# A change to a kernel

A Trainium2 kernel in Tile. Each change is traced through the code before it is run; then its result is given, and at the end why.

## The kernel

This version passes the check below. Parts that the changes do not touch are left out, as marked.

~~~python
import math
from contextlib import ExitStack
import concourse.bass as bass
import concourse.tile as tile
from concourse import mybir
from concourse.bass import ds
from concourse.masks import make_identity
from concourse._compat import with_exitstack
F32 = mybir.dt.float32
BF16 = mybir.dt.bfloat16
I32 = mybir.dt.int32
AF = mybir.ActivationFunctionType
# ... lines 13 to 16 left out
P = 128
KS = 19
NO_NODE = 1 << 20
MASKED = -1.0e30
FLOOR = -1.0e29
EPS = 1e-5
SLOPE = 0.2
# ... lines 24 to 32 stand in the diff
BITS = 6
OWN = 1024
def rows_bcast(src: bass.AP, n: int) -> bass.AP:
    return bass.AP(tensor=src.tensor, offset=src.offset, ap=[[0, P], [1, n]])
def node_ranges(n: int, mean: float) -> list[tuple[int, int]]:
    wander = math.sqrt(mean - 1.0) / mean**1.5
    out = []
    for k in range(n):
# ... lines 41 to 43 left out
        out.append((max(lo, 0) if k else 0, min(hi, P)))
    out[-1] = (out[-1][0], P if out[-1][1] > P // 2 else P // 2)
    return out
def general_path(
# ... lines 48 to 51 left out
    dst: bass.AP,
# ... lines 53 to 55 left out
    bias: bass.AP,
# ... lines 57 to 63 left out
):
    nc = tc.nc
    N, D = x.shape
    E = src.shape[0]
    L, R = w_rel.shape[0], w_rel.shape[1]
    KH = D // P
    NT = -(-N // P)
    BP = -(-E // (P * KS))
    EP = BP * KS
    NB = P * BP
    HX = D + 1
    groups = [list(range(g, min(g + 4, NT))) for g in range(0, NT, 4)]
    def rows(t: int) -> int:
        return min(P, N - t * P)
    consts = ctx.enter_context(tc.tile_pool(name="consts", bufs=1))
    dram = ctx.enter_context(tc.tile_pool(name="dram", bufs=1, space=DRAM))
# ... lines 80 to 85 left out
    eps = consts.tile([P, 1], F32)
    nc.vector.memset(eps, EPS)
    etab = dram.tile([NB + P, 3 * KS], I32)
    xr = dram.tile([N, R * D], F32)
# ... lines 90 to 92 left out
    first = consts.tile([1, NT], I32)
    span_i = consts.tile([1, 1], I32)
    with tc.tile_pool(name="prep", bufs=1) as prep, \
            tc.tile_pool(name="prep_ps", bufs=1, space=PSUM) as prep_ps:
# ... lines 97 to 131 left out
        for t_, base, step, n, mult in ((begins, 0, P, NT, 0), (ends, P, P, NT, 0),
                                        (up, 1, 1, BP, BP), (down, NB, -1, BP, -BP)):
# ... lines 134 to 164 left out
    def windows(body):
        nc.vector.tensor_copy(first, first0)
        with tc.For_i(0, span, P):
            with tc.tile_pool(name="ewp", bufs=4) as ewp:
                for t in range(NT):
                    at = nc.sync.value_load(first[0:1, t:t + 1], min_val=0, max_val=NB)
# ... lines 171 to 183 left out
    def load_x(pool, ts: list[int]):
        xt = pool.tile([P, 4, D], F32, name="xt")
# ... lines 186 to 194 left out
    def normalized(pool, xt: bass.AP, n: int):
        mv = pool.tile([P, 4, 2], F32, name="mv")
# ... lines 197 to 200 left out
        rstd = pool.tile([P, 4], F32, name="rstd")
# ... lines 202 to 215 left out
    with tc.tile_pool(name="weights", bufs=2) as wp:
        def load_weights(l: int):
# ... lines 218 to 223 left out
            bb = wp.tile([P, D], F32, name="bb")
            nc.sync.dma_start(bb, rows_bcast(bias[l], D))
            return wr, wo, bb
        def transform(pool, ps_pool, t: int, ht: bass.AP, weights):
            wr, wo, bb = weights
# ... lines 229 to 240 left out
            po = ps_pool.tile([P, D], F32, name="po", bufs=2)
# ... lines 242 to 245 left out
        with tc.tile_pool(name="tw", bufs=3) as tw, \
                tc.tile_pool(name="tps", bufs=2, space=PSUM) as tps:
            for ts in groups:
                xt = load_x(tw, ts)
# ... lines 250 to 252 left out
        for l in range(L):
            if l + 1 < L:
                weights = load_weights(l + 1)
            with tc.tile_pool(name="sw", bufs=2) as sw, \
                    tc.tile_pool(name="sps", bufs=2, space=PSUM) as sps:
# ... lines 258 to 270 left out
            if l + 1 < L:
                with tc.tile_pool(name="tw", bufs=3) as tw, \
                        tc.tile_pool(name="tps", bufs=2, space=PSUM) as tps:
# ... lines 274 to 281 left out
    for to, of in ((bv_s, bv), (wq_s, wq), (wk_s, wk)):
# ... lines 283 to 285 left out
    for to, of in ((bq_s, bq), (bk_s, bk)):
# ... lines 287 to 294 left out
    with tc.tile_pool(name="hw", bufs=3) as hw, \
            tc.tile_pool(name="hps", bufs=2, space=PSUM) as hps:
        for ts in groups:
            xt = load_x(hw, ts)
# ... lines 299 to 318 left out
    with tc.tile_pool(name="aw", bufs=2) as aw, \
            tc.tile_pool(name="aps", bufs=2, space=PSUM) as aps:
        chunks = [list(range(g, min(g + 4, KS))) for g in range(0, KS, 4)]
        def attend(t: int, ew, local):
# ... lines 323 to 352 left out
            po = aps.tile([P, D], F32, name="po")
            for js in chunks:
# ... lines 355 to 358 left out
                if js[0] % 8:
                    nc.scalar.copy(ex[:, :len(js), :], pe[:, :len(js), :])
                else:
                    nc.vector.tensor_copy(ex[:, :len(js), :], pe[:, :len(js), :])
                for i, j in enumerate(js):
                    nc.tensor.matmul(po, ex[:, i, :], rows_e[:, j, :D],
                                     start=(j == 0), stop=(j == KS - 1))
            v = val[:, t, :]
            nc.vector.scalar_tensor_tensor(v, v, corr, po, op0=ALU.mult, op1=ALU.add)
        windows(attend)
    nc.vector.tensor_scalar_max(s_n, s_n, 1e-30)
    nc.vector.reciprocal(s_n, s_n)
    for ts in groups:
        for t in ts:
            nc.vector.scalar_tensor_tensor(val[:, t, :], val[:, t, :], s_n[:, t:t + 1],
                                           acc[:, t, :], op0=ALU.mult, op1=ALU.add)
# ... lines 375 to 382 left out
def kernel_body(
# ... lines 384 to 387 left out
    dst: bass.AP,
# ... lines 389 to 391 left out
    bias: bass.AP,
# ... lines 393 to 399 left out
):
    nc = tc.nc
    N, D = x.shape
    E = src.shape[0]
    L, R = w_rel.shape[0], w_rel.shape[1]
# ... lines 405 to 412 stand in the diff
    NB = -(-NC // PB)
    NW = -(-(NC - LAST) // CW) + 1
    NLONG = NC - LAST - (NW - 1) * (CW - 1)
    NS = NW - 1 - NLONG
    runs = [(0, NLONG, 0, CW), (NLONG, NS, NLONG * CW, CW - 1), (NW - 1, 1, NC - LAST, LAST)]
    sizes = [k for _, n, _, k in runs for _ in range(n)]
    first_c = [sum(sizes[:t]) for t in range(NW)]
    ranges = {k: node_ranges(k, NC * P / N) for k in (CW, CW - 1, LAST)}
    spans = {k: ranges[k][-1][1] for k in ranges}
    SEG = R * P
    WMAX = R * max(b - a for n in ranges for a, b in ranges[n])
    groups = [list(range(g, min(g + 4, NT))) for g in range(0, NT, 4)]
    def rows(t: int) -> int:
        return min(P, N - t * P)
    keep = ctx.enter_context(tc.tile_pool(name="keep", bufs=1))
    dram = ctx.enter_context(tc.tile_pool(name="tables", bufs=1, space=DRAM))
# ... lines 429 to 433 left out
    eps = keep.tile([P, 1], F32)
    nc.vector.memset(eps, EPS)
    tab = [dram.tile([N + P, 3 * D], BF16, name=f"tab{i}") for i in range(L)]
    hx = dram.tile([N + P, HX], F32, name="hx")
    xa = dram.tile([N + P, D], F32, name="xa")
    src_t = keep.tile([P, NC], I32)
    seg = keep.tile([P, NC], F32)
    seg_p = keep.tile([P, NW], F32)
    loc = keep.tile([P, NC], F32)
    loc_p = keep.tile([P, NW], F32)
    own = keep.tile([P, NC], BF16)
    lane = keep.tile([P, 1], F32)
    base = keep.tile([1, NW], F32)
    base_i = keep.tile([1, NW], I32)
# ... lines 448 to 450 left out
    def by_window(a: bass.AP):
        return [(slice(w, w + n), a[:, c:c + n * k].rearrange("p (t k) -> p t k", k=k), k)
                for w, n, c, k in runs]
    def in_front(a: bass.AP):
        for w, n, c, k in runs:
            i = 0 if w else 1
            yield (slice(w + i, w + n), a[:, c - 1 + i * k:c + (n - 1) * k:k])
    first = ctx.enter_context(ExitStack())
    nw = first.enter_context(tc.tile_pool(name="nw", bufs=3))
    with tc.tile_pool(name="prep", bufs=1) as prep, \
            tc.tile_pool(name="prep_ps", bufs=1, space=PSUM) as prep_ps:
        WL = WIDE + 2
        LB = NG // GP
        def load_edges(name: str, a: bass.AP, front: int, fill: int, eng):
            s = prep.tile([PB, NB, WL], I32, name=name)
# ... lines 466 to 472 stand in the diff
                b = 0
# ... lines 474 to 495 stand in the diff
        col = prep.tile([PB, 8], F32)
        nc.gpsimd.iota(lane, pattern=[[0, 1]], base=0, channel_multiplier=1,
                       allow_small_or_imprecise_dtypes=True)
        place, t0 = col[:, 0:1], col[:, 1:2]
        nc.vector.tensor_copy(place, lane[:PB])
        for h in range(1, GP):
            nc.vector.tensor_scalar(t0, lane[:PB], h * GK - 0.5, -float(GK), op0=ALU.is_ge,
# ... lines 503 to 506 left out
        not_last = prep.tile([PB, 1], I32)
        nc.vector.tensor_scalar(not_last, place, GK - 1.5, -1.0, op0=ALU.is_le, op1=ALU.mult)
        is_last = col[:, 2:3]
        nc.vector.tensor_single_scalar(is_last, place, GK - 1.5, op=ALU.is_ge)
        off = col[:, 3:4]
        nc.vector.tensor_scalar(off, place, float(STEP - P), float(-LEAD - OWN), op0=ALU.mult,
                                op1=ALU.add)
        low = prep.tile([PB, NB], I32)
        nc.vector.tensor_scalar(low, first_d, off, None, op0=ALU.add)
        dif = prep.tile([PB, NB, WIDE + 1], I32)
        nc.vector.tensor_tensor(dif, dst_r[:, :, 1:], dst_r[:, :, :WIDE + 1], ALU.subtract)
        ahead = prep.tile([PB, NB, WIDE], I32)
        nc.vector.tensor_tensor(ahead, dst_r[:, :, :WIDE],
                                low.unsqueeze(2).to_broadcast([PB, NB, WIDE]), ALU.subtract)
        tag = prep.tile([PB, NB, WIDE], I32)
        nc.vector.scalar_tensor_tensor(tag, ahead, 8.0, typ_r[:, :, :WIDE], op0=ALU.mult,
                                       op1=ALU.add)
        nxt = prep.tile([PB, NB, WIDE], I32)
        nc.vector.scalar_tensor_tensor(nxt, typ_r[:, :, 1:WIDE + 1], 1.0, dif[:, :, 1:],
                                       op0=ALU.add, op1=ALU.mult)
        nc.vector.scalar_tensor_tensor(tag, nxt, 512.0, tag, op0=ALU.mult, op1=ALU.add)
        word = [prep.tile([PB, NB, WIDE], I32, name=f"word{i}") for i in range(2)]
        nc.vector.scalar_tensor_tensor(word[0], src_r[:, :, :WIDE], 14, tag,
                                       op0=ALU.logical_shift_left, op1=ALU.bitwise_or)
        some = prep.tile([PB, NB, WIDE], I32)
        nc.vector.tensor_scalar(some, dif[:, :, :WIDE], 0.0, -1.0, op0=ALU.is_equal,
# ... lines 533 to 539 stand in the diff
        nc.vector.tensor_scalar(some[:, LB, :], dst_r[:, LB, :WIDE], float(N), -1.0,
                                op0=ALU.is_lt, op1=ALU.mult)
        nc.vector.tensor_tensor(word[0][:, LB, :], word[0][:, LB, :], some[:, LB, :],
                                ALU.bitwise_and)
        with tc.tile_pool(name="moves", bufs=1, space=PSUM) as mps:
            n = WIDE
            for k in range(BITS):
                a, z = word[k % 2], word[(k + 1) % 2]
                m = mps.tile([PB, NB, WIDE + 1], I32, name="m")
# ... lines 549 to 556 left out
        done = word[BITS % 2][:, :, :P]
        parts_f = {}
        for name, shift, mask in (("src", 14, (1 << 13) - 1), ("at", 0, (OWN + 63) * 8),
                                  ("rel", 0, 7), ("own", 9, 15)):
            i_ = prep.tile([PB, NB, P], I32, name=f"{name}_i")
            nc.vector.tensor_scalar(i_, done, shift, mask, op0=ALU.logical_shift_right,
                                    op1=ALU.bitwise_and)
            f = prep.tile([PB, NB, P], F32, name=f"{name}_f")
            nc.scalar.copy(f, i_)
            parts_f[name] = f
        def turned(name: str):
            for b in range(0, NB, 4):
                pt = prep_ps.tile([P, 4 * PB], F32, name="turn", bufs=3)
                c0, c1 = b * PB, min((b + 4) * PB, NC)
                for i in range(b, min(b + 4, NB)):
# ... lines 572 to 574 left out
                yield pt[:, :c1 - c0], slice(c0, c1)
        for pt, cs in turned("src"):
            nc.vector.tensor_copy(src_t[:, cs], pt)
        low_f = prep.tile([PB, NB], F32)
        nc.vector.tensor_scalar_mul(low_f, low, float(R))
        diag = prep.tile([PB, NB, PB], F32)
        nc.vector.tensor_tensor(
            diag[:PB], ident[:PB, :PB].unsqueeze(1).to_broadcast([PB, NB, PB]),
            low_f[:PB].unsqueeze(2).to_broadcast([PB, NB, PB]), ALU.mult)
# ... lines 584 to 594 left out
        for pt, cs in turned("at"):
            nc.vector.tensor_tensor(dst_t[:, cs], pt, low_b[:, cs], ALU.add)
        for pt, cs in turned("rel"):
            nc.vector.tensor_tensor(seg_t[:, cs], pt, dst_t[:, cs], ALU.add)
        for pt, cs in turned("own"):
            nc.scalar.copy(own[:, cs], pt)
        front = prep.tile([1, NW], F32)
        nc.vector.memset(front[:, 0:1], -1.0)
        for at, view, k in by_window(dst_t):
            nc.vector.tensor_scalar_mul(base[:, at], view[0:1, :, 0], 1.0 / R)
        for at, view in in_front(dst_t):
            nc.vector.tensor_scalar_mul(front[:, at], view[0:1, :], 1.0 / R)
        nc.vector.tensor_copy(base_i, base)
        b_ps = prep_ps.tile([P, NW], F32)
        nc.tensor.matmul(b_ps, ones[0:1], base, start=True, stop=True)
        base_b = prep.tile([P, NW], F32)
        nc.vector.tensor_copy(base_b, b_ps)
        seg_b = prep.tile([P, NW], F32)
        nc.vector.tensor_scalar_mul(seg_b, b_ps, float(R))
# ... lines 614 to 616 left out
        for n in ranges:
# ... lines 618 to 620 left out
            for k, (lo, hi) in enumerate(ranges[n]):
                nc.gpsimd.memset(lows[n][:, k:k + 1], float(R * lo))
                nc.gpsimd.memset(lows_n[n][:, k:k + 1], float(lo))
                nc.gpsimd.memset(wides[n][:, k:k + 1], float(R * (hi - lo)))
        over = prep.tile([P, NC], F32)
        for (at, l_v, n), (_, d_v, _), (_, sg_v, _), (_, st_v, _), (_, o_v, _) in zip(
                by_window(loc), by_window(dst_t), by_window(seg), by_window(seg_t),
                by_window(over)):
            shape = [P, at.stop - at.start, n]
            nc.vector.scalar_tensor_tensor(
                l_v, d_v, 1.0 / R, base_b[:, at].unsqueeze(2).to_broadcast(shape),
                op0=ALU.mult, op1=ALU.subtract)
            nc.vector.tensor_tensor(sg_v, st_v, seg_b[:, at].unsqueeze(2).to_broadcast(shape),
                                    ALU.subtract)
            nc.vector.tensor_tensor(sg_v, sg_v, lows[n].unsqueeze(1).to_broadcast(shape),
                                    ALU.subtract)
            nc.vector.tensor_tensor(o_v, sg_v, wides[n].unsqueeze(1).to_broadcast(shape),
                                    ALU.subtract)
        nc.vector.memset(loc_p[:, 0:1], -1.0)
        nc.vector.memset(seg_p[:, 0:1], -1.0)
        for at, view in in_front(dst_t):
            nc.vector.scalar_tensor_tensor(loc_p[:, at], view, 1.0 / R, base_b[:, at],
                                           op0=ALU.mult, op1=ALU.subtract)
        for at, view in in_front(seg_t):
# ... lines 645 to 651 stand in the diff
            nc.vector.tensor_reduce(v, a, AX.X if len(a.shape) == 2 else AX.XY, ALU.max)
            nc.vector.tensor_scalar_add(v, v, -(most + 0.5))
        def at_least(a: bass.AP, least: float):
            v = next(vs)
# ... lines 656 to 677 stand in the diff
                nc.vector.tensor_scalar(t_[:rows_, bs], ahead[:rows_, bs, end], -1.0,
                                        float(OWN + end - (P - 1)), op0=ALU.mult, op1=ALU.add)
                nc.vector.tensor_scalar(t_[:rows_, bs], t_[:rows_, bs], is_last[:rows_], None,
                                        op0=ALU.mult)
                at_most(t_[:rows_, bs], 0.0)
        if REST:
            at_most(first_d[:, LB:LB + 1], float(N - (REST - KR * P)))
        row = prep.tile([1, NW], F32)
        nc.vector.tensor_sub(row, front, base)
        at_most(row, -1.0)
        row = prep.tile([1, NW], F32)
        nc.vector.tensor_sub(row[:, :NW - 1], base[:, 1:], base[:, :NW - 1])
        at_most(row[:, :NW - 1], float(P))
        at_most(base[:, 0:1], 0.0)
        at_most(base[:, NW - 2:NW - 1], float(N - P))
        at_most(base[:, NW - 1:NW], float(N - 1))
        at_least(base[:, NW - 1:NW], float(N - spans[LAST]))
        bad = prep.tile([P, 1], F32)
        nc.vector.tensor_reduce(bad, viol, AX.X, ALU.max)
# ... lines 697 to 699 left out
        nc.vector.tensor_reduce(bad_m, bad_ps[0:1, :], AX.X, ALU.max)
        bad_f = prep.tile([1, 1], F32)
        nc.vector.tensor_single_scalar(bad_f, bad_m, 0.0, op=ALU.is_ge)
        nc.vector.tensor_copy(bad_i, bad_f)
        lane_w = prep.tile([P, 1], F32)
        nc.vector.tensor_add(lane_w, lane, base_b[:, NW - 1:NW])
# ... lines 706 to 726 stand in the diff
    zero_f = nw.tile([P, HX], F32, bufs=1)
    nc.gpsimd.memset(zero_f, 0.0)
    nc.scalar.dma_start(hx[N:N + P, :], zero_f)
    for ts in groups:
        n = len(ts)
        xt = nw.tile([P, 4, D], F32, name="xt", bufs=6)
        whole = rows(ts[-1]) == P
        if whole:
            nc.sync.dma_start(
                xt[:, :n, :],
                x[ts[0] * P:(ts[-1] + 1) * P, :].rearrange("(t p) d -> p t d", p=P))
        else:
# ... lines 739 to 745 stand in the diff
        for i in range(n):
            nc.scalar.activation(xt[:, i, :], xt[:, i, :], AF.Relu, bias=shift[:, i:i + 1],
                                 scale=rstd[:, i:i + 1])
        hml = nw.tile([P, 4, 3, D], BF16, name="hml")
        nc.scalar.copy(hml[:, :n, 0, :], xt[:, :n, :])
        nc.vector.tensor_sub(xt[:, :n, :], xt[:, :n, :], hml[:, :n, 0, :])
        nc.scalar.copy(hml[:, :n, 1, :], xt[:, :n, :])
        nc.vector.tensor_sub(hml[:, :n, 2, :], xt[:, :n, :], hml[:, :n, 1, :])
        if whole:
            r0, r1 = ts[0] * P, (ts[-1] + 1) * P
            nc.sync.dma_start(tab[0][r0:r1, :].rearrange("(t p) w -> p t w", p=P),
                              hml[:, :n].rearrange("p t s d -> p t (s d)"))
        else:
            for i, t in enumerate(ts):
                nc.sync.dma_start(tab[0][t * P:t * P + rows(t), :],
                                  hml[:rows(t), i].rearrange("p s d -> p (s d)"))
    first.close()
    def ordered_path():
# ... lines 764 to 767 left out
        k_n = cst.tile([P, NW], F32)
        loops = cst.tile([P, NW, P], BF16)
        wv_s = cst.tile([P, KH, D], F32)
        bv_s = cst.tile([P, D], F32)
        bs = path.enter_context(tc.tile_pool(name="bs", bufs=3))
        def gather(to: bass.AP, table: bass.AP, index: bass.AP):
            nc.gpsimd.indirect_dma_start(
                out=to, out_offset=None, in_=table[:N, :],
                in_offset=bass.IndirectOffsetOnAxis(ap=index, axis=0))
        def at_base(t: int, after: bass.AP):
            first = bs.tile([1, 1], I32, name="first")
            nc.vector.scalar_tensor_tensor(first, after[0:1, 0:1], 0.0, base[:, t:t + 1],
                                           op0=ALU.mult, op1=ALU.add)
            return nc.sync.value_load(first[0:1, 0:1], min_val=0,
                                      max_val=N - P if t < NW - 1 else N - 1)
        with ExitStack() as s:
            s.enter_context(tc.manual_schedule())
            wp = s.enter_context(tc.tile_pool(name="weights", bufs=1))
            mp = s.enter_context(tc.tile_pool(name="msgs", bufs=26))
            raw = s.enter_context(tc.tile_pool(name="raw", bufs=1))
            op = s.enter_context(tc.tile_pool(name="hots", bufs=2))
            xp = s.enter_context(tc.tile_pool(name="owns", bufs=1))
            ap_ = s.enter_context(tc.tile_pool(name="aggs", bufs=2))
            rp = s.enter_context(tc.tile_pool(name="rows", bufs=1))
            one = s.enter_context(tc.tile_pool(name="ones", bufs=1))
# ... lines 793 to 799 stand in the diff
                              one.tile([P, 1], F32, name=f"b{name}"),
                              one.tile([P, D], F32, name=f"u{name}"),
                              one.tile([P, 1], F32, name=f"c{name}")])
            ones_p = one.tile([P, P], F32)
            nc.vector.memset(ones_p, 1.0)
            ident_b = one.tile([P, P], BF16)
            nc.vector.tensor_copy(ident_b, ident)
            def load_weights(l: int):
                wr = wp.tile([P, KH, R, D], F32, name="wr")
# ... lines 809 to 813 left out
                bb = wp.tile([P, D], F32, name="bb")
                nc.scalar.dma_start(bb, rows_bcast(bias[l], D))
                return wr, wo, bb
            def load_head():
                nc.scalar.dma_start(wv_s, wv.rearrange("(k p) e -> p k e", p=P))
                nc.scalar.dma_start(bv_s, rows_bcast(bv, D))
                for (w, b, _, _), w_of, b_of in zip(heads, (wq, wk), (bq, bk)):
                    nc.scalar.dma_start(w, rows_bcast(w_of, D))
                    nc.scalar.dma_start(b, rows_bcast(b_of, 1))
            def turn_heads():
                for w, b, u, c in heads:
                    scr = rp.tile([P, D], F32, name="scr")
                    col = rp.tile([P, KH], F32, name="col")
                    diag = rp.tile([P, KH, P], F32, name="x_t", bufs=2)
                    pt = ops.tile([P, KH, P], F32, name="pt")
                    for h in range(KH):
                        nc.vector.scalar_tensor_tensor(
                            scr, wv_s[:, h, :], 1.0, w, op0=ALU.mult, op1=ALU.mult,
                            accum_out=col[:, h:h + 1])
# ... lines 833 to 836 left out
                    nc.scalar.copy(u, pt.rearrange("p h f -> p (h f)"))
                    nc.vector.scalar_tensor_tensor(scr, bv_s, 1.0, w, op0=ALU.mult, op1=ALU.mult,
                                                   accum_out=c)
                    nc.vector.tensor_add(c, c, b)
            raw_k = [n // 2 for n in sizes]
            raws = []
            for t in range(NW):
                c = first_c[t] + raw_k[t]
# ... lines 845 to 852 stand in the diff
                nc.scalar.activation(msg[:, 0, :], v, AF.Relu)
                yield
                nc.vector.scalar_tensor_tensor(v, v, 0.0, msg[:, 0, :], op0=ALU.max,
                                               op1=ALU.subtract)
                nc.scalar.copy(msg[:, 1, :], v)
                yield
                nc.vector.tensor_sub(msg[:, 2, :], v, msg[:, 1, :])
                yield
            def count_loops(t: int):
                n = sizes[t]
                c0 = first_c[t]
                width = max(hi - lo for lo, hi in ranges[n])
                rel = op.tile([P, CW], F32, name="rel")
                nc.vector.tensor_sub(rel[:, :n], loc[:, c0:c0 + n], lows_n[n])
                hot = op.tile([P, CW, WMAX // R], BF16, name="hot_n")
                nc.vector.tensor_tensor(
                    hot[:, :n, :width], up[:, :width].unsqueeze(1).to_broadcast([P, n, width]),
                    rel[:, :n].unsqueeze(2).to_broadcast([P, n, width]), ALU.is_equal)
                yield
                pl = ops.tile([P, P], F32, name="pl")
                for k, (lo, hi) in enumerate(ranges[n]):
                    nc.tensor.matmul(pl[:, lo:hi], own[:, c0 + k:c0 + k + 1].to_broadcast([P, P]),
                                     hot[:, k, :hi - lo], start=(k == 0), stop=(k == n - 1),
                                     skip_group_check=True)
                    if k % 2:
                        yield
                nc.scalar.copy(loops[:, t, :spans[n]], pl[:, :spans[n]])
                yield
            def own_rows(t: int, xt: bass.AP):
                m = spans[sizes[t]]
                x_t = rp.tile([P, KH, P], F32, name="x_t", bufs=2)
                by = xp.tile([P, KH, R, P], F32, name="by")
                pt = ops.tile([P, KH, P], F32, name="pt")
                for k in range(KH):
                    for i in range(3):
                        nc.tensor.matmul(pt[:, k, :m], xt[:m, i, k * P:(k + 1) * P],
                                         ident_b[:m, :m], start=(k == 0 and i == 0),
                                         stop=(k == KH - 1 and i == 2), skip_group_check=True)
                nc.scalar.copy(x_t[:, :, :m], pt[:, :, :m])
                yield x_t, by
                for r in range(R):
                    nc.vector.scalar_tensor_tensor(
                        by[:, :, r, :m], loops[:, t, :m].unsqueeze(1).to_broadcast([P, KH, m]),
                        float(r + 1), x_t[:, :, :m], op0=ALU.is_equal, op1=ALU.mult)
                    if r % 2:
                        yield x_t, by
            def evacuate(banks, half: int, ag: bass.AP, by: bass.AP):
                for h in range(KH):
                    ns = slice(half * (P // 2), (half + 1) * (P // 2))
                    nc.vector.tensor_tensor(
                        ag[:, h, :, ns], banks[half][h].rearrange("p (n r) -> p r n", r=R),
                        by[:, h, :, ns], ALU.add)
            def finish(l: int, at, x_t: bass.AP, x0, ag: bass.AP, weights, t: int):
# ... lines 906 to 916 stand in the diff
                for i in range(parts):
                    upto = len(todo) * (i + 1) // parts
                    for r, h in todo[done:upto]:
                        if r < R:
                            nc.tensor.matmul(po[:m], ag[:, h, r, :m], wr[:, h, r, :],
                                             start=(r == 0 and h == 0), stop=False,
                                             skip_group_check=True)
                        else:
                            nc.tensor.matmul(po[:m], x_t[:, h, :m], wo[:, h, :], start=False,
# ... lines 926 to 951 stand in the diff
                for c, (_, _, u, off) in enumerate(heads):
                    nc.vector.scalar_tensor_tensor(scr[:m], row[:m, :D], 1.0, u[:m], op0=ALU.mult,
                                                   op1=ALU.mult, accum_out=qk[:m, c:c + 1])
                    to = k_n[:m, t:t + 1] if c else row[:m, D:HX]
# ... lines 956 to 962 stand in the diff
            for l in range(L):
                weights = load_weights(l)
                if l == L - 1:
                    load_head()
                hots: list[tuple[bass.AP, bass.AP | None]] = []
                def make_hots():
                    i = len(hots)
                    t, k = order[i]
                    n = min(2, sizes[t] - k)
                    hot_p = None
                    if k == 0 and t > 0:
                        hot_p = op.tile([P, R], BF16, name="hot_p", bufs=3)
                        nc.vector.tensor_scalar(hot_p, up[:, :R], seg_p[:, t:t + 1], None,
                                                op0=ALU.is_equal)
                    width = R * max(hi - lo for lo, hi in ranges[sizes[t]][k:k + n])
                    pair = op.tile([P, 2, WMAX], BF16, name="hots", bufs=5)
                    nc.vector.tensor_tensor(
                        pair[:, :n, :width], up[:, :width].unsqueeze(1).to_broadcast([P, n, width]),
                        seg[:, i:i + n].unsqueeze(2).to_broadcast([P, n, width]), ALU.is_equal)
                    for j in range(n):
                        hots.append((pair[:, j, :], hot_p if j == 0 else None))
                while len(hots) < AHEAD:
# ... lines 985 to 1006 stand in the diff
                        begun = [False, False]
                        ag = ap_.tile([P, KH, R, P], F32, name="ag")
                    for b in halves:
                        if banks[b] is None:
                            banks[b] = [gps.tile([P, SEG // 2], F32, name="bank")
                                        for _ in range(KH)]
                    def add(msg, hot, lo: int, hi: int):
                        cuts = [(max(lo, b * SEG // 2), min(hi, (b + 1) * SEG // 2), b)
                                for b in range(2)]
                        cuts = [c for c in cuts if c[0] < c[1]]
                        for h in range(KH):
                            for s_ in range(3):
                                w = msg[:, s_, h * P:(h + 1) * P]
                                for a, z, b in cuts:
                                    nc.tensor.matmul(
                                        banks[b][h][:, a - b * SEG // 2:z - b * SEG // 2], w,
                                        hot[:, a - lo:z - lo],
                                        start=(not begun[b] and s_ == 0), stop=False,
# ... lines 1025 to 1036 stand in the diff
                        msg = mp.tile([P, 3, D], BF16, name="msg")
                        gather(msg.rearrange("p s d -> p (s d)"), tab[l], src_t[:, i:i + 1])
                    if len(hots) < min(i + AHEAD, len(order)):
                        make_hots()
                    hot, hot_p = hots[i]
                    if hot_p is not None:
# ... lines 1043 to 1064 stand in the diff
        with ExitStack() as s:
            mp = s.enter_context(tc.tile_pool(name="heads", bufs=48))
            ep = s.enter_context(tc.tile_pool(name="edges", bufs=6))
            cp = s.enter_context(tc.tile_pool(name="logits", bufs=2))
            rp = s.enter_context(tc.tile_pool(name="rows2", bufs=2))
            aps = s.enter_context(tc.tile_pool(name="aps", bufs=1, space=PSUM))
            NE = CW + 2
            ahead = None
            for t in range(NW):
                n, m = sizes[t], spans[sizes[t]]
                refs = [] if ahead is None else [(ahead, loc_p[:, t:t + 1])]
                for k in range(n):
# ... lines 1077 to 1079 left out
                    refs.append((msg, loc[:, c:c + 1]))
                ahead = refs[-1][0]
                mine = rp.tile([P, HX], F32, name="mine")
                refs.append((mine, lane))
                chunks = [list(range(g, min(g + 4, len(refs)))) for g in range(0, len(refs), 4)]
                sm = rp.tile([P, 8], F32, name="sm")
# ... lines 1086 to 1089 left out
                tops = rp.tile([P, 4], F32, name="tops")
                for g, js in enumerate(chunks):
                    pq = aps.tile([P, 4, P], F32, name="pq", bufs=3)
                    for i, j in enumerate(js):
                        other = ep.tile([P, P], F32, name="other")
                        nc.vector.tensor_scalar(other[:, :m], up[:, :m], refs[j][1], None,
                                                op0=ALU.not_equal)
                        if j == 0:
                            at = at_base(t, other)
                            xt = rp.tile([P, D], F32, name="xt")
                            nc.sync.dma_start(xt[:m], xa[ds(at, m), :])
                            nc.vector.tensor_add(xt[:m], xt[:m], bv_s[:m])
                            nc.sync.dma_start(mine, hx[ds(at, P), :])
                        qm = ep.tile([P, P], F32, name="qm")
                        nc.scalar.activation(qm[:, :m], other[:, :m], AF.Identity, scale=MASKED,
                                             bias=refs[j][0][:, D:HX])
# ... lines 1106 to 1108 left out
                    nc.scalar.activation(to, flat, AF.Identity, scale=SLOPE, bias=k2)
                    nc.vector.tensor_reduce(tops[:m, g:g + 1], flat, AX.X, ALU.max)
                    nc.vector.scalar_tensor_tensor(to, flat, k1, to, op0=ALU.add, op1=ALU.max)
# ... lines 1112 to 1114 left out
                nc.vector.tensor_scalar(m2, top, SLOPE, k2, op0=ALU.mult, op1=ALU.add)
# ... lines 1116 to 1138 left out
                po = aps.tile([P, D], F32, name="po")
# ... lines 1140 to 1163 left out
def kernel(**inputs):
# ... lines 1165 to 1171 left out
    for name in _INS:
# ... lines 1173 to 1176 left out
        args.append(nc.dram_tensor(f"in_{name}_dram", a.shape, _mybir.dt.from_np(a.dtype),
# ... lines 1178 to 1184 left out
~~~

## The check

Each version is built for the chip and then run in the instruction-level simulator with its race detector on. The run must end, and the outputs must be finite and agree with the reference within bounds. A version can fail by a data race, a semaphore race, a deadlock, NaN or inf, wrong values, a read of memory that it has not written, or a refusal by the build. The simulator fills memory that was never written with NaN and refuses most reads of bytes that still belong to an earlier tile. Tile gives a tile its slot at its first write; tiles of one tag take their slots in the order in which the code first writes them, while other ready work may be reordered; a deadlock over slots is found when the kernel is built.

## Change 1, to the kernel above

~~~diff
--- before.py
+++ after.py
@@ -24,9 +24,9 @@
 CW = 14
 LAST = 5
 SPREAD = 4.25
-GR = 36
-GK = 34
-GP = 3
+GE = 4336
+GK = 32
+GP = 4
 STEP = 135
 LEAD = 4
 WIDE = 191
@@ -405,8 +405,8 @@
     KH = D // P
     HX = D + 1
     NT = -(-N // P)
-    NG = E // (GR * P)
-    REST = E - NG * GR * P
+    NG = E // GE
+    REST = E - NG * GE
     KR = -(-math.ceil(REST * (1 - N / E) + 4) // P) if REST else 0
     NC = NG * GK + KR
     PB = GP * GK
@@ -466,7 +466,7 @@
             nc.vector.memset(s[:, 0, :LEAD], front)
             nc.vector.memset(s[:, LB, :], fill)
             def load(to: bass.AP, g: int, i: int, dims):
-                at = a.offset + g * GR * P + i * STEP - LEAD
+                at = a.offset + g * GE + i * STEP - LEAD
                 eng.dma_start(to, bass.AP(tensor=a.tensor, offset=at, ap=dims))
             for h in range(GP):
                 nb = (NG - h + GP - 1) // GP
@@ -474,22 +474,25 @@
                 if h == 0:
                     eng.dma_start(s[0:1, 0, LEAD:], bass.AP(
                         tensor=a.tensor, offset=a.offset, ap=[[0, 1], [1, WL - LEAD]]))
-                    load(s[1:GK, 0, :], 0, 1, [[STEP, GK - 1], [1, WL]])
+                    for i, j in ((1, GK // 2), (GK // 2, GK)):
+                        load(s[i:j, 0, :], 0, i, [[STEP, j - i], [1, WL]])
                     b = 1
                 load(s[h * GK:(h + 1) * GK, b:nb, :], b * GP + h, 0,
-                     [[STEP, GK], [GP * GR * P, nb - b], [1, WL]])
-            for i in range(KR):
-                p = NG % GP * GK + i
+                     [[STEP, GK], [GP * GE, nb - b], [1, WL]])
+            p = NG % GP * GK
+            whole = min(KR, (REST + LEAD - WL) // STEP + 1)
+            load(s[p:p + whole, LB, :], NG, 0, [[STEP, whole], [1, WL]])
+            for i in range(whole, KR):
                 n = min(WL, REST - i * STEP + LEAD)
-                load(s[p:p + 1, LB, :n], NG, i, [[0, 1], [1, n]])
+                load(s[p + i:p + i + 1, LB, :n], NG, i, [[0, 1], [1, n]])
             return s
         first_d = prep.tile([PB, NB], I32)
         nc.vector.memset(first_d, 0)
         for h in range(GP):
             nb = (NG + (1 if REST else 0) - h + GP - 1) // GP
             nc.sync.dma_start(first_d[h * GK:(h + 1) * GK, :nb], bass.AP(
-                tensor=dst.tensor, offset=dst.offset + h * GR * P,
-                ap=[[0, GK], [GP * GR * P, nb], [1, 1]]))
+                tensor=dst.tensor, offset=dst.offset + h * GE,
+                ap=[[0, GK], [GP * GE, nb], [1, 1]]))
         dst_r = load_edges("dst_r", dst, -1, N, nc.sync)
         typ_r = load_edges("typ_r", edge_type, 0, 0, nc.scalar)
         src_r = load_edges("src_r", src, -1, N, nc.scalar)
@@ -533,7 +536,7 @@
                                 op1=ALU.mult)
         nc.vector.tensor_tensor(word[0], word[0], some, ALU.bitwise_and)
         for part, m in ((slice(0, LEAD), not_first),
-                        (slice(GR * P - (GK - 1) * STEP + LEAD, WIDE), not_last)):
+                        (slice(GE - (GK - 1) * STEP + LEAD, WIDE), not_last)):
             w_ = word[0][:, :, part]
             nc.vector.tensor_tensor(w_, w_, m.unsqueeze(2).to_broadcast(
                 [PB, NB, part.stop - part.start]), ALU.bitwise_and)
@@ -645,7 +648,9 @@
             nc.vector.tensor_tensor(seg_p[:, at], view, seg_b[:, at], ALU.subtract)
         viol = prep.tile([P, 20], F32)
         nc.vector.memset(viol, -1.0)
-        vs = iter(range(20))
+        counts = viol[:PB, 17:20]
+        vs = iter(range(17))
+        ns = iter(range(3))
         def at_most(a: bass.AP, most: float):
             v = next(vs)
             v = viol[:a.shape[0], v:v + 1]
@@ -656,22 +661,26 @@
             v = viol[:a.shape[0], v:v + 1]
             nc.vector.tensor_reduce(v, a, AX.X if len(a.shape) == 2 else AX.XY, ALU.min)
             nc.vector.tensor_scalar(v, v, -1.0, least - 0.5, op0=ALU.mult, op1=ALU.add)
+        def count_of():
+            i = next(ns)
+            return counts[:, i:i + 1]
         at_most(over, -1.0)
         scr = prep.tile([P, NC], F32)
         nc.vector.scalar_tensor_tensor(scr, seg, float(-4 * OWN), seg, op0=ALU.is_gt, op1=ALU.mult)
         at_least(scr, 0.0)
         wide = prep.tile([PB, NB, WIDE], F32)
-        at_least(dif[:PB], 0.0)
-        nc.vector.tensor_tensor(wide[:PB], src_r[:PB, :, :WIDE], dst_r[:PB, :, :WIDE],
-                                ALU.is_equal)
-        nc.vector.tensor_tensor(wide[:PB], dif[:PB, :, :WIDE], wide[:PB], ALU.subtract)
-        at_most(wide[:PB], 0.0)
-        nc.vector.tensor_tensor(wide[:PB], dif[:PB, :, :WIDE], dif[:PB, :, 1:], ALU.add)
-        at_most(wide[:PB], 1.0)
+        least = prep.tile([PB, NB, WIDE + 1], F32)
+        nc.scalar.activation(least, dif, AF.Relu, scale=-1.0, accum_out=count_of())
+        nc.vector.tensor_tensor(wide, src_r[:, :, :WIDE], dst_r[:, :, :WIDE], ALU.not_equal)
+        nc.vector.scalar_tensor_tensor(wide, wide, 1.0, dif[:, :, :WIDE], op0=ALU.mult,
+                                       op1=ALU.mult, accum_out=count_of())
+        nc.vector.scalar_tensor_tensor(wide, dif[:, :, :WIDE], 1.0, dif[:, :, 1:], op0=ALU.mult,
+                                       op1=ALU.mult, accum_out=count_of())
+        nc.vector.tensor_scalar_add(counts, counts, -0.5)
         for rows_, bs in ((PB, slice(0, LB)), (NG % GP * GK + KR, slice(LB, LB + 1))):
             at_least(ahead[:rows_, bs, 0], float(OWN))
             at_most(ahead[:rows_, bs, WIDE - 1], float(OWN + (1 << BITS) - 1))
-        end = GR * P - 1 - (GK - 1) * STEP + LEAD
+        end = GE - 1 - (GK - 1) * STEP + LEAD
         for rows_, bs in ((PB, slice(0, LB)), (NG % GP * GK, slice(LB, LB + 1))):
             if rows_:
                 t_ = prep.tile([PB, NB], F32, name="t_", bufs=2)
@@ -706,21 +715,15 @@
         nc.vector.tensor_copy(last_i, lane_w)
         nc.vector.tensor_scalar_min(lane_w, lane_w, float(N - 1))
         nc.vector.tensor_copy(last_c, lane_w)
-    def split(hml: bass.AP, v: bass.AP, work: bass.AP, first: str):
-        nc.scalar.activation(hml[:, 0, :], v, AF.Relu if first == "relu" else AF.Copy)
-        nc.vector.scalar_tensor_tensor(work, v, 0.0, hml[:, 0, :], op0=ALU.max, op1=ALU.subtract)
-        nc.scalar.copy(hml[:, 1, :], work)
-        nc.vector.tensor_sub(hml[:, 2, :], work, hml[:, 1, :])
-    def statistics(pool, xt: bass.AP, n: int, m: int = P):
+    def moments(pool, xt: bass.AP, n: int, m: int = P):
         mv = pool.tile([P, 4, 2], F32, name="mv")
         for i in range(n):
             st = pool.tile([P, 6], F32, name="st")
             nc.vector.bn_stats(st[:m], xt[:m, i, :])
             nc.vector.bn_aggr(mv[:m, i, :], st[:m])
-        rstd = pool.tile([P, 4], F32, name="rstd")
-        nc.scalar.activation(rstd[:m, :n], mv[:m, :n, 1], AF.Sqrt, bias=eps[:m])
-        nc.vector.reciprocal(rstd[:m, :n], rstd[:m, :n])
-        return mv, rstd
+        std = pool.tile([P, 4], F32, name="std")
+        nc.scalar.activation(std[:m, :n], mv[:m, :n, 1], AF.Sqrt, bias=eps[:m])
+        return mv, std
     zero = nw.tile([P, 3 * D], BF16, bufs=1)
     nc.gpsimd.memset(zero, 0.0)
     nc.scalar.dma_start(tab[0][N:N + P, :], zero)
@@ -739,7 +742,8 @@
             nc.vector.memset(xt[:, n - 1, :], 0.0)
             for i, t in enumerate(ts):
                 nc.sync.dma_start(xt[:rows(t), i, :], x[t * P:t * P + rows(t), :])
-        mv, rstd = statistics(nw, xt, n)
+        mv, rstd = moments(nw, xt, n)
+        nc.vector.reciprocal(rstd[:, :n], rstd[:, :n])
         shift = nw.tile([P, 4], F32, name="shift")
         nc.vector.scalar_tensor_tensor(shift[:, :n], mv[:, :n, 0], -1.0, rstd[:, :n],
                                        op0=ALU.mult, op1=ALU.mult)
@@ -793,7 +797,8 @@
             gps = s.enter_context(tc.tile_pool(name="gps", bufs=4, space=PSUM))
             ops = s.enter_context(tc.tile_pool(name="ops", bufs=1, space=PSUM))
             AHEAD = 5
-            STEPS = CW - 1
+            FROM, UPTO = 2, CW - 3
+            STEPS = UPTO + 3
             heads = []
             for name in ("q", "k"):
                 heads.append([one.tile([P, D], F32, name=f"w{name}"),
@@ -845,8 +850,10 @@
                 raws.append(raw.tile([P, 1, D], F32, name=f"raw{t}"))
                 gather(raws[t][:, 0, :], x, src_t[:, c:c + 1])
             def norm_split(msg: bass.AP, xr: bass.AP):
-                mv, rstd = statistics(rp, xr, 1)
+                mv, std = moments(rp, xr, 1)
                 yield
+                nc.vector.reciprocal(std[:, :1], std[:, :1])
+                rstd = std
                 v = xr[:, 0, :]
                 nc.vector.tensor_scalar(v, v, mv[:, 0, 0:1], rstd[:, 0:1], op0=ALU.subtract,
                                         op1=ALU.mult)
@@ -906,11 +913,12 @@
                 wr, wo, bb = weights
                 m = spans[sizes[t]]
                 last = l + 1 == L
-                yield
-                parts = STEPS - (4 if last else 2)
                 if last and x0 is None:
                     x0 = rp.tile([P, D], F32, name="x0")
                     nc.sync.dma_start(x0, x[ds(at, P), :])
+                for _ in range(FROM):
+                    yield
+                parts = UPTO - FROM
                 todo = [(r, h) for r in range(R) for h in range(KH)] + [(R, h) for h in range(KH)]
                 po = ops.tile([P, D], F32, name="po")
                 done = 0
@@ -926,26 +934,33 @@
                                              stop=(h == KH - 1), skip_group_check=True)
                     done = upto
                     yield
-                nc.vector.tensor_add(po[:m], po[:m], bb[:m])
+                v = rp.tile([P, D], F32, name="v")
+                nc.vector.tensor_add(v[:m], po[:m], bb[:m])
                 if not last:
                     hml = rp.tile([P, 3, D], BF16, name="hml")
-                    split(hml[:m], po[:m], po[:m], "relu")
+                    nc.scalar.activation(hml[:m, 0, :], v[:m], AF.Relu)
+                    yield
+                    nc.vector.scalar_tensor_tensor(v[:m], v[:m], 0.0, hml[:m, 0, :], op0=ALU.max,
+                                                   op1=ALU.subtract)
+                    nc.scalar.copy(hml[:m, 1, :], v[:m])
+                    yield
+                    nc.vector.tensor_sub(hml[:m, 2, :], v[:m], hml[:m, 1, :])
                     nc.sync.dma_start(tab[l + 1][ds(at, m), :],
                                       hml[:m].rearrange("p s d -> p (s d)"))
-                    yield
                     return
                 x1 = rp.tile([P, 1, D], F32, name="x1")
-                nc.vector.scalar_tensor_tensor(x1[:m, 0, :], po[:m], 0.0, x0[:m], op0=ALU.max,
+                nc.vector.scalar_tensor_tensor(x1[:m, 0, :], v[:m], 0.0, x0[:m], op0=ALU.max,
                                                op1=ALU.add)
+                mv, rstd = moments(rp, x1, 1, m)
+                nc.sync.dma_start(xa[ds(at, m), :], x1[:m, 0, :])
                 yield
-                mv, rstd = statistics(rp, x1, 1, m)
+                nc.vector.reciprocal(rstd[:m, :1], rstd[:m, :1])
                 shift = rp.tile([P, 1], F32, name="shift")
                 nc.vector.scalar_tensor_tensor(shift[:m], mv[:m, 0, 0:1], -1.0, rstd[:m, 0:1],
                                                op0=ALU.mult, op1=ALU.mult)
                 row = rp.tile([P, HX], F32, name="row")
                 nc.scalar.activation(row[:m, :D], x1[:m, 0, :], AF.Relu, bias=shift[:m],
                                      scale=rstd[:m, 0:1])
-                nc.sync.dma_start(xa[ds(at, m), :], x1[:m, 0, :])
                 yield
                 scr = rp.tile([P, D], F32, name="scr")
                 qk = rp.tile([P, 2], F32, name="qk")
@@ -956,7 +971,6 @@
                     nc.vector.tensor_add(to, qk[:m, c:c + 1], off[:m])
                     if c == 0:
                         nc.sync.dma_start(hx[ds(at, m), :], row[:m])
-                yield
             order = [(t, k) for t in range(NW) for k in range(sizes[t])]
             for _ in count_loops(0):
                 pass
@@ -985,22 +999,29 @@
                     make_hots()
                 ahead = None
                 unfinished = []
-                banks = begun = ag = at = x0 = x_t = by = rows_of = counts = None
+                to_copy = []
+                banks = begun = ag = x0 = x_t = by = rows_of = counts = None
+                own_of = {}
+                def load_own(t: int):
+                    at = nc.sync.value_load(base_i[0:1, t:t + 1], min_val=0,
+                                            max_val=N - P if t < NW - 1 else N - 1)
+                    m = spans[sizes[t]]
+                    xt = rp.tile([P, 3, D], BF16, name="xt", bufs=2)
+                    nc.sync.dma_start(xt[:m].rearrange("p s d -> p (s d)"),
+                                      tab[l][ds(at, m), :])
+                    own_of[t] = (at, xt)
+                load_own(0)
                 for i, (t, k) in enumerate(order):
                     n = sizes[t]
+                    final = t == NW - 1
                     lo, hi = ranges[n][k]
                     halves = [b for b in range(2) if R * lo < (b + 1) * SEG // 2
                               and R * hi > b * SEG // 2]
                     if k == 0:
-                        at = nc.sync.value_load(base_i[0:1, t:t + 1], min_val=0,
-                                                max_val=N - P if t < NW - 1 else N - 1)
-                        m = spans[n]
-                        xt = rp.tile([P, 3, D], BF16, name="xt")
-                        nc.sync.dma_start(xt[:m].rearrange("p s d -> p (s d)"),
-                                          tab[l][ds(at, m), :])
+                        at, xt = own_of.pop(t)
                         rows_of = own_rows(t, xt)
-                        counts = count_loops(t + 1) if l == 0 and t < NW - 1 else iter(())
-                        if l == L - 1 and t == NW - 1:
+                        counts = count_loops(t + 1) if l == 0 and not final else iter(())
+                        if l == L - 1 and final:
                             x0 = one.tile([P, D], F32, name="x0_last")
                             gather(x0, x, last_c)
                         banks = [None, None]
@@ -1025,12 +1046,6 @@
                                         skip_group_check=True)
                         for _, _, b in cuts:
                             begun[b] = True
-                    if l == 0 and k == 0:
-                        raw_m = op.tile([P, 3, D], BF16, name="raw_m", bufs=2)
-                        made = norm_split(raw_m, raws[t])
-                    if l == 0:
-                        for _ in range(-(-4 // raw_k[t])):
-                            next(made, None)
                     if l == 0 and k == raw_k[t]:
                         msg = raw_m
                     else:
@@ -1043,22 +1058,35 @@
                         add(ahead, hot_p, 0, R)
                     add(msg, hot, R * lo, R * hi)
                     ahead = msg
-                    final = t == NW - 1
-                    for _ in range(2 if final and k else k >= 3):
+                    for c in to_copy:
+                        evacuate(*c)
+                    to_copy = []
+                    if 0 in halves and (k == n - 1 or R * ranges[n][k + 1][0] >= SEG // 2):
+                        to_copy.append((banks, 0, ag, by))
+                    if k == n - 1 and banks[1] is not None:
+                        to_copy.append((banks, 1, ag, by))
+                    if l == 0:
+                        if k == 0:
+                            raw_m = op.tile([P, 3, D], BF16, name="raw_m", bufs=2)
+                            made = norm_split(raw_m, raws[t])
+                        if k >= raw_k[t] - 4:
+                            next(made, None)
+                        if k:
+                            next(counts, None)
+                    for _ in range(0 if k == 0 else 2 if final else k == 1 or k >= 3):
                         x_t, by = next(rows_of, (x_t, by))
-                    if 0 in halves and (k == n - 1 or R * ranges[n][k + 1][0] >= SEG // 2):
-                        evacuate(banks, 0, ag, by)
-                    if k == n - 1 and banks[1] is not None:
-                        evacuate(banks, 1, ag, by)
-                    if l == 0:
-                        next(counts, None)
+                    if k == CW // 2 and not final:
+                        load_own(t + 1)
                     for _ in range(-(-STEPS // (n - 1)) if final else 1):
-                        while unfinished and next(unfinished[0], "done") == "done":
-                            unfinished.pop(0)
+                        for f in list(unfinished):
+                            if next(f, "done") == "done":
+                                unfinished.remove(f)
                     if l == L - 1 and i == CW // 2:
                         turn_heads()
                     if k == n - 1:
                         unfinished.append(finish(l, at, x_t, x0, ag, weights, t))
+                for c in to_copy:
+                    evacuate(*c)
                 for f in unfinished:
                     for _ in f:
                         pass
~~~

### Trace

1. The hunks in order.
- Constants: `GR` gives way to `GE = 4336`, `GK = 32`, `GP = 4`, so `PB` goes from 102 to 128.
- `NG`/`REST` and the offsets in `load_edges` and `first_d` use `GE`. The first group's load is cut in two. The rest group gets one strided load of `whole` rows.
- The `not_last` slice and `end` use `GE`.
- `viol` is split into columns 0–16 (`vs`) and 17–19 (`counts`). Three checks become accumulated sums. There is a new tile `least`.
- `split` goes and `statistics` becomes `moments` (tag `std`). Callers take the reciprocal, in `norm_split` after a yield.
- `finish`: `FROM`, `UPTO`, new tile `v`, and the yields move.
- Main loop: `load_own` with `xt` `bufs=2`; `evacuate` delayed through `to_copy`; the `norm_split` stepping moves behind `add` with a new condition; `unfinished` steps every member.

2. Geometry. (GK−1)·STEP = 31·135 = 4185. The `not_last` slice starts at 4336−4185+4 = 155 and `WIDE` is 191, so it is not empty. `end` = 4335−4185+4 = 154, inside 191. Partitions reach 4·32 = 128, the limit exactly. `load` for i=1 covers rows 1..15 and for i=16 rows 16..31, and row 0 has its own load, so group 0 is fully covered.

3. Rest rows. A row i may read `WL` = 193 elements when i·135−4+193 ≤ REST, so i ≤ (REST+4−193)/135 floored. `whole` is that plus one, which is right. The others take `min(WL, REST - i*STEP + LEAD)`. N and E are not printed, so whether the last full group's overhang of 38 edges (4181+193−4336) stays inside E cannot be formed from the printed lines; the former overhang was 36.

4. PSUM in prep. `turn` is [P, 4·128] F32 = 2048 bytes, exactly one bank. `m` takes NB·768 bytes per partition, and NB cannot grow with a larger `PB` for nearly the same NC. The lines that build `low_b` are left out.

5. Does `vs` still suffice at 17? Uses: `over`, `scr` (2), the two-trip bounds loop (4, total 6), the `t_` loop (up to 2, total 8), REST (9), two `row` checks (11), four `base` checks (15). Fifteen ≤ 17. `count_of` is called three times for three columns. The `memset` of `viol` precedes them, and if the sums are zero the columns become −0.5 (−1.5 if an accumulator output added onto the −1.0), below zero in both cases.

6. Are the accumulated forms legal? `least` and `wide` are F32 and `counts` is F32; only inputs are int32. The Trainium skill's DVE operand page says accumulator reads reject int32 tensors; here the output and accumulator are not int32. Valid edges make each term zero: fill rows have dst = src = N, so `not_equal` gives 0 at the jump to N.

7. `evacuate` delay. At k=n−1 half 1 is queued with the current `banks`, `ag`, `by`. The next window's k=0 first rebinds `banks` and `ag`, but the tuple holds the old ones. `bank` has four slots. With KH=2, the new half 0 takes the slots that the old half 0 gave back in mid-window, and the old half 1 is read at k=0 right after `add`. `by` has one slot, and the next `own_rows` body starts only at k=1, behind that read.

8. Is `by` complete before it is read? `rows_of` is stepped at k=1,3,4,5,6 in a 14-chunk window. With R ≤ 8 that is the first yield plus four pairs, done at k=6. Half 0 ends near node 64, about k=8. In the last window (n=5) there are two steps per k from k=1, so six by k=3, and the queue made at k=4 is run after the loop. That holds.

9. `finish` for window t is appended at k=n−1, stepped at k=0 and k=1 of the next window (two yields), and reads `ag` at k=2, after the evacuation at k=0. At the end of a layer, `for c in to_copy: evacuate(*c)` precedes draining `unfinished`. `load_own(t+1)` at k=7 is reached in every window of 13 or 14 chunks; `own_of.pop(t)` always finds its entry.

10. `norm_split`. Its steps are: (1) `moments`, yield; (2) reciprocal, normalise, `activation(msg[:, 0, :], v, AF.Relu)`, yield; (3) subtract, `nc.scalar.copy(msg[:, 1, :], v)`, yield; (4) `tensor_sub(msg[:, 2, :], ...)`, yield. Four `next` calls are needed before `raw_m` is whole.

11. Who steps it before the read? The reader is `if l == 0 and k == raw_k[t]: msg = raw_m`, then `add(msg, hot, ...)`, which loops `for s_ in range(3)` over `msg[:, s_, ...]`. The new stepping is behind `add`: `if k >= raw_k[t] - 4: next(made, None)`, once per k. `raw_k` is `n // 2`.
- n=14: raw_k=7, steps at k=3,4,5,6: four before k=7. Whole.
- n=13: raw_k=6, steps at k=2..5: four. Whole.
- n=LAST=5, t=NW−1: raw_k=2, and k ≥ −2 is always true, yet only k=0 and k=1 come before k=2. Two calls.

12. Does anything else step `made` in the last window? The old block ran `-(-4 // raw_k[t])` = 2 calls per k, ahead of `add`, making four by k=1. That block is removed and nothing replaces the factor. The extra steps for `final` apply to `rows_of` and `unfinished` only.

13. So at l=0, t=NW−1, k=2, plane 0 of `raw_m` is written, while planes 1 and 2 are not. The matmuls with `s_=1` and `s_=2` are traced before `copy(msg[:, 1, :])` (behind `add` at k=2) and `tensor_sub(msg[:, 2, :])` (at k=3). Dependencies follow the traced order, so those later writes wait for the reads, never the other way. `raw_m` has two slots; the slot was last filled by window NW−3, so planes 1 and 2 still hold that tile's bytes. If that slot had been fresh they would be NaN fill. The read is refused in either case.

14. Remaining places. `v` in `rp` (one slot) is read and rewritten only inside one `finish` before the next reaches that point: `UPTO+3` = 14 steps against 13 or 14 per window, and the tail ends ahead of the successor's matmuls. `std` across the yield is shared with no other `moments` caller in the same layer when L > 1.

15. Weighing. The geometry and the check sums hold as far as printed; the E bound and the `low_b` lines are open. The short last window is certain on every schedule, since the code itself emits the read before the writes. Forecast: the simulator stops at the layer-0 matmul of the last window, on bytes of `raw_m` that still belong to an earlier tile.

Verdict before the run: it reads memory that it has not written, or goes out of bounds (chance of passing: 4 in 100).

### Result

The version read memory that it had not written, or went out of bounds.

~~~text
RuntimeError: Attempt to read data for sbuf tensor raw_m_16825 (id: 2114) accessed memory that's potentially conflicting with
  - raw_m_16295 (line 1070, id: 2050)
~~~

## Trying a fix

Steps 11 to 13 found this fault. The message's `raw_m_16825` is the tile read, and `raw_m_16295`, from line 1070, is the earlier one whose bytes remain. The removed factor `-(-4 // raw_k[t])` must return, giving two steps per chunk where `raw_k[t]` is 2.

~~~diff
--- before.py
+++ after.py
@@ -1071,5 +1071,6 @@
                             made = norm_split(raw_m, raws[t])
                         if k >= raw_k[t] - 4:
-                            next(made, None)
+                            for _ in range(-(-4 // raw_k[t])):
+                                next(made, None)
                         if k:
                             next(counts, None)
~~~

The factor is 1 for `raw_k` of 7 and 6, so the long windows keep their order. For `raw_k` of 2 it is 2, and four steps at k=0 and k=1 fill all three planes before the read at k=2. No tile or slot is added. The risk left is what the stop hid: the last layer's reordered `finish` and the values from the delayed `evacuate`, which hold as far as printed. Chance of passing: 85 in 100.

The patched version passed the check.

The pass confirms that four steps ahead of the read at k=2 clear the stop; it does not test the hunks of change 1 one by one, and the patched version was not run on a chip. It cures the fault, keeps the stepping behind `add` and adds none in long windows. "Must return" is too strong: for `raw_k` 2, all four steps at k=0 would also serve. No other printed place needs the mend.

## Why change 1 failed

A plane that a staged writer fills has to be written earlier in the code than its first read. Tile takes its dependencies from that order, so a write that stands later waits for the read. Before the change, `-(-4 // raw_k[t])` steps per chunk stood ahead of `add`, which gave at least four for every window size.

The rule on reading an earlier tile's bytes is the checker's. A chip would likely multiply stale middle and low parts into the sums without any refusal (not run); the size of the error is unclear.

The trace in hindsight. The forecast was right. Steps 10 to 13 decided it, by counting two calls against the four needed.

Step 9 is false for the last window: "reads `ag` at k=2". With `STEPS` 14 and n-1 = 4, `-(-STEPS // (n - 1))` gives 4 steps at k=0, so the third reads `ag` at k=0, still behind the evacuation.

Step 6 is false in "fill rows have dst = src = N, so `not_equal` gives 0 at the jump". The term at the jump compares src and dst of the last real edge, so it is zero only if that edge is a self-loop.

Step 7's "With KH=2" is a guess, as D is not printed. The E bound of step 3 rested on the values of N and E, which are not printed, and `low_b` of step 4 on left-out lines; the patched version passes with them unchanged.

To carry over. When a generator that fills a tile in stages is moved behind the consumer, or its calls per trip are changed, count the calls made before the first read for every window size, the shortest one above all.
